# A change to a kernel

A Trainium2 kernel in raw Bass. Each change is traced through the code before it is run; then its result is given, and at the end why.

## The inputs

From the reference program:

~~~python
kernel_name = 'mk_xattn_ffn_d1_seqx_r2_e8ff2b'
~~~

The reference program's inputs, by name, type and shape:

~~~text
x: float32 [2, 2048, 512]
ctx_768: float32 [2, 77, 384]
L0_xattn_Wq: float32 [512, 1024]
L0_xattn_Wk: float32 [384, 1024]
L0_xattn_Wv: float32 [384, 1024]
L0_xattn_Wout: float32 [1024, 512]
L0_xattn_bout: float32 [512]
L0_ffn_W_r: float32 [512, 512]
L0_ffn_W_k: float32 [512, 512]
L0_ffn_W_v: float32 [512, 512]
L0_ffn_mu_r: float32 [512]
L0_ffn_mu_k: float32 [512]
~~~

## The kernel

This version passes the check below. Parts that the changes do not touch are left out, as marked.

~~~python
from contextlib import ExitStack
import concourse.bass as bass
from concourse import mybir
F32 = mybir.dt.float32
F32R = mybir.dt.float32r
ALU = mybir.AluOpType
ACT = mybir.ActivationFunctionType
X = mybir.AxisListType.X
P = 128
Q = 32
HEADS = 8
STRETCH = 1.5
EPS = 1e-5
BANK = 512
def xattn_ffn(nc, x, ctx_768, Wq, Wk, Wv, Wout, bout, W_r, W_k, W_v, mu_r, mu_k, out):
    batches, seq, D = x.shape
    C = ctx_768.shape[2]
    J = ctx_768.shape[0] * ctx_768.shape[1]
# ... lines 19 to 21 left out
    DC = D // P
# ... lines 23 to 28 left out
    HPB = BANK // J
    HEAD_BANKS = [(b, min(b + HPB, HEADS)) for b in range(0, HEADS, HPB)]
    assert len(HEAD_BANKS) == 3 and GROUPS_PER_BATCH == 4
    SCALE = float(DH) ** -0.5
    HJ = HEADS * J
    QK = 2 * J
    FULL = QK // Q
    REST = QK - FULL * Q
    BLOCKS = FULL + 2
    WIDE = BLOCKS * Q
    HIGH1, ONE1 = QK, QK + REST
# ... lines 40 to 47 stand in the diff
    xt = x.rearrange("b s d -> (b s) d")
    yt = out.rearrange("b s d -> (b s) d")
    ctx_rows = ctx_768.rearrange("b s d -> (b s) d")
# ... lines 51 to 57 stand in the diff
        def size_of(shape):
            n = 4
            for s in shape[1:]:
                n *= s
            return -(-n // 32) * 32
        def sb(name, shape, dt=F32, at=None):
            offset = cursor[0] if at is None else at
            if at is None:
                cursor[0] += size_of(shape)
            assert offset + size_of(shape) <= nc.sbuf_top, (name, offset, size_of(shape), nc.sbuf_top)
            return nc.alloc_sbuf_tensor_at(name, shape, dt, offset=offset)
        A_hi = sb("A_hi", [P, DC, HJ], F32R)
# ... lines 70 to 79 stand in the diff
            WT[w] = (sb(f"W{w}T_hi", [P, DC, D], F32R), sb(f"W{w}T_lo", [P, DC, D], F32R))
        x_in = [sb(f"x_in{i}", [P, D]) for i in range(4)]
        normed = sb("normed", [P, D])
        normed2 = sb("normed2", [P, D])
        handed = sb("handed", [P, D])
# ... lines 85 to 92 left out
        at_pT = cursor[0]
        pT_hi = sb("pT_hi", [P, BLOCKS, P], F32R)
        at_pT_rows = cursor[0]
        pT = sb("pT", [P, BLOCKS, P])
        pT_lo = sb("pT_lo", [P, FULL, P], F32R, at=at_pT_rows)
        at_x2 = cursor[0]
        x2 = [sb(f"x2_{i}", [P, D]) for i in range(4)]
        at_mix = cursor[0]
# ... lines 101 to 106 left out
        at_act = cursor[0]
# ... lines 108 to 110 left out
        at_gate = cursor[0]
        gate = [sb(f"gate{i}", [P, D]) for i in range(2)]
        delta = [sb(f"delta{i}", [P, DC, P], at=at_gate + i * size_of([P, D])) for i in range(2)]
        at_xn2T = cursor[0]
# ... lines 115 to 133 left out
        inv_sum = sb("inv_sum", [P, HEADS])
        ctx_sum = sb("ctx_sum", [P, CC])
        ctx_shift = sb("ctx_shift", [P, CC])
        wq = sb("wq", [P, DC, inner], at=at_ffn_weights)
        wqT = sb("wqT", [P, HEADS, D], at=at_ffn_weights + size_of([P, DC, inner]))
# ... lines 139 to 145 stand in the diff
        ctx0 = sb("ctx0", [P, C], at=at)
        at += size_of([P, C])
# ... lines 148 to 168 stand in the diff
        T = [bank(f"ffn{i}") for i in range(3)]
        O = bank("attended")
        XB = bank("spare")
        def sem(name):
            return stack.enter_context(nc.semaphore(name))
# ... lines 174 to 176 left out
        wv_loaded, wout_loaded, mu_loaded = sem("wv_loaded"), sem("wout_loaded"), sem("mu_loaded")
# ... lines 178 to 183 left out
        early_loaded = sem("early_loaded")
        ctxT_turned, ctx_summed, ctx_shifted, ctxT_keys_ready, ctxT_ready = (
# ... lines 186 to 200 stand in the diff
            sem("xn_ready"))
        xn_stored, xn_handed = sem("xn_stored"), sem("xn_handed")
# ... lines 203 to 225 left out
        def is_tile(t):
            return not isinstance(t, int) or 0 <= t < TILES
# ... lines 228 to 247 left out
        def by_quarter(rows):
            return rows[:].rearrange("p (q c i) -> p c q i", q=4, i=Q)
        def head_columns(h):
            return h // 2, slice((h % 2) * J, (h % 2 + 1) * J)
        WQ_BANKS = T + [XB]
        A_BANKS = [S, T]
# ... lines 254 to 260 stand in the diff
            wk_rows = Wk.rearrange("(c p) n -> p c n", p=P)
            wq_rows = Wq.rearrange("(c p) n -> p c n", p=P)
# ... lines 263 to 265 left out
            sp.dma_start(ctx1[:], ctx_rows[P:J, :]).then_inc(ctx_loaded, 16)
            for b, (h0, h1) in enumerate(HEAD_BANKS):
                sp.dma_start(wk[:, :, h0 * P:h1 * P], wk_rows[:, :, h0 * P:h1 * P]).then_inc(wk_loaded[b], 16)
                if b == 0:
                    sp.dma_start(x_in[0][:], xt[0:P, :]).then_inc(x_loaded[0], 16)
            for i in range(4):
                cols = slice(2 * i * P, 2 * (i + 1) * P)
                sp.dma_start(wq[:, :, cols], wq_rows[:, :, cols]).then_inc(wq_loaded[i], 16)
            sp.dma_start(x_in[1][:], xt[P:2 * P, :]).then_inc(x_loaded[1], 16)
            load_rows(wv, Wv, wv_loaded)
            sp.dma_start(x_in[2][:], xt[2 * P:3 * P, :]).then_inc(x_loaded[2], 16)
            load_rows(wout, Wout, wout_loaded)
# ... lines 278 to 310 stand in the diff
            def hand(dram, t, landed):
                rows = dram[bass.ds(t * P, P), :].rearrange("(r i) (q k) -> q i r k", i=Q, q=4)
                for q in range(4):
                    sp.dma_start(handed[q * Q:(q + 1) * Q, :].rearrange("i (r k) -> i r k", r=4), rows[q]
# ... lines 315 to 336 left out
            def hand_x2(t):
                sp.wait_ge(xn2_stored, 16 * (t + 1))
                if not begun(t - 1):
                    sp.wait_ge(x_turned, 5)
                elif begun(t - 2) and is_tile(t + 3):
                    sp.wait_ge(x_turned, t + 4)
                else:
                    sp.wait_ge(xn2T_ready, t)
                hand(x2_dram, t, xn2_handed)
# ... lines 346 to 351 left out
            def step(g, s):
# ... lines 353 to 358 left out
                if is_tile(t + 3):
                    hand_x(t + 3)
                if is_tile(t + 2):
                    store_probs(t + 2)
                if is_tile(t + 4) and is_tile(t):
# ... lines 364 to 392 stand in the diff
            store_x2(0)
            hand_probs(2)
            hand_x2(0)
# ... lines 396 to 406 left out
        def _(te):
            def three_passes(psum, left, right, first, last):
                te.matmul(psum, left[0], right[0], start=first, stop=False)
                te.matmul(psum, left[0], right[1], start=False, stop=False)
                return te.matmul(psum, left[1], right[0], start=False, stop=last)
            def turn_x(t):
                te.wait_ge(xn_ready, t + 1)
                if begun(t - 1):
                    te.wait_ge(xT_ready, t)
                rows = normed2 if t else normed
                for c in range(DC):
                    last = te.transpose(O[:, c * P:(c + 1) * P], rows[:, c * P:(c + 1) * P], identity[:])
                last.then_inc(x_turned, 1)
            def scores(t):
                te.wait_ge(xT_ready, t + 1)
                for b, (h0, h1) in enumerate(HEAD_BANKS):
                    if begun(t - 1):
                        te.wait_ge(exp_done, 3 * t + b - 2)
                    n0, n1 = h0 * J, h1 * J
                    for c in range(DC):
                        last = three_passes(S[b][:, 0:n1 - n0], (xT_hi[:, c, :], xT_lo[:, c, :]),
                                            (A_hi[:, c, n0:n1], A_lo[:, c, n0:n1]), c == 0, c == DC - 1)
                    last.then_inc(scores_done, 1)
            def attend(t):
                if begun(t - 1):
                    te.wait_ge(x2_ready, t)
                for g, (c0, c1) in enumerate(P_GROUPS):
# ... lines 434 to 440 stand in the diff
                    te.wait_ge(packed_ready, 2)
                te.matmul(O[:], pT_hi[:, FULL, :], B_packed[:, 0, :], start=False, stop=False)
                last = te.matmul(O[:], pT_hi[:, FULL + 1, :], B_packed[:, 1, :], start=False, stop=True)
                last.then_inc(attended, 1)
            def ffn_rows(bank, parts, j, weights, ready=None):
                for c in range(DC):
                    if ready and c % 2 == 0:
                        te.wait_ge(ready[0], ready[1] + c // 2)
                    rows = tuple(p[:, c, j * P:(j + 1) * P] for p in parts)
                    last = three_passes(bank[:], rows, tuple(w[:, c, :] for w in weights), c == 0, c == DC - 1)
                return last
            def gate_rows(q, j):
                if begun(q - 1) or j:
                    te.wait_ge(gate_ready, 2 * q + j)
                te.wait_ge(mixed_split["r"], 2 * q + j + 1)
                ffn_rows(T[0], (mixed_hi["r"], mixed_lo["r"]), j, WT["r"]).then_inc(r_done, 1)
            def key_columns(q):
                te.wait_ge(mixed_split["k"], 2 * q + 2)
                for j in range(2):
                    if begun(q - 1):
                        te.wait_ge(gated, 2 * q + j - 1)
                    for m in (2 * j, 2 * j + 1):
                        for c in range(DC):
                            cols = tuple(w[:, c, m * P:(m + 1) * P] for w in WT["k"])
                            last = three_passes(T[1 + j][:, (m % 2) * 2 * P:(m % 2 + 1) * 2 * P], cols,
                                                (mixed_hi["k"][:, c, :], mixed_lo["k"][:, c, :]),
                                                c == 0, c == DC - 1)
                    last.then_inc(k_done, 1)
            def value_rows(q, j):
                te.wait_ge(square_ready, 2 * q + j + 1)
                ffn_rows(T[1 + j], (act_hi, act_lo), j, WT["v"], (act_split, 2 * q + 1)).then_inc(kv_done, 1)
            def turn_weights(chunks):
                for n in chunks:
                    w, c = "krv"[n // DC], n % DC
# ... lines 475 to 480 stand in the diff
                    last.then_inc(W_turned, 1)
            def step(g, s):
                t, q, half = place(g, s)
                if is_tile(t + 2):
                    scores(t + 2)
                if is_tile(t):
                    attend(t)
                if is_pair(q) and half == 0:
                    gate_rows(q, 0)
                    key_columns(q)
                if is_pair(q) and half == 1:
# ... lines 492 to 505 stand in the diff
                te.transpose(XB[:, c * J:c * J + P], ctx0[:, c * P:(c + 1) * P], identity[:])
                last = te.transpose(XB[:, c * J + P:(c + 1) * J], ctx1[:, c * P:(c + 1) * P],
                                    identity[0:J - P, 0:J - P])
            last.then_inc(ctxT_turned, 1)
            te.wait_ge(ctxT_keys_ready, 1)
            for b, (h0, h1) in enumerate(HEAD_BANKS):
                te.wait_ge(wk_loaded[b], 16)
                for h in range(h0, h1):
                    for c in range(CC):
                        last = te.matmul(S[b][:, (h - h0) * J:(h - h0 + 1) * J], wk[:, c, h * P:(h + 1) * P],
                                         ctxT_keys[:, c, :], start=(c == 0), stop=(c == CC - 1))
                last.then_inc(keys_done, 1)
            for h in range(HEADS):
# ... lines 519 to 524 left out
                for c in range(DC):
                    last = te.transpose(WQ_BANKS[h % len(WQ_BANKS)][:, c * P:(c + 1) * P],
                                        wq[:, c, h * P:(h + 1) * P], identity[:])
                last.then_inc(wq_turned, 1)
            turn_x(0)
            for c in range(DC):
                if c >= 2:
                    te.wait_ge(A_ready, 3 * (c - 1))
                for b, (h0, h1) in enumerate(HEAD_BANKS):
                    if c == 0:
                        te.wait_ge(kT_ready, b + 1)
                        te.wait_ge(wqT_even_ready, (h1 + 1) // 2)
                        te.wait_ge(wqT_odd_ready, h1 // 2)
                    if c == 1 and b == 0:
                        te.wait_ge(wqT_even_ready, HEADS // 2)
                        te.wait_ge(wqT_odd_ready, HEADS // 2)
                    for h in range(h0, h1):
# ... lines 542 to 571 stand in the diff
            copy = nc.scalar.copy
            def x_norm(t, slot):
                act_e.wait_ge(shift1_ready, t + 1)
                if begun(t - 3):
                    act_e.wait_ge(xn_stored, 16 * (t - 2))
                elif begun(t - 2):
                    act_e.wait_ge(x_turned, 1)
                to = x_view((normed, normed2)[t]) if turned_by_pe(t) else by_quarter(normed)
                rows = x_in[slot] if slot is not None else x_early
                rows = x_view(rows) if turned_by_pe(t) else in_quarters(rows)
                nc.scalar.activation(to, rows, ACT.Identity, bias=shift1[:], scale=rstd1[:]).then_inc(xn_ready, 1)
            def x2_norm(t, slot):
                act_e.wait_ge(shift2_ready, t + 1)
                if begun(t - 1):
                    act_e.wait_ge(xn2_stored, 16 * t)
                else:
                    act_e.wait_ge(x_turned, 2)
                nc.scalar.activation(by_quarter(normed2), in_quarters(x2[slot]), ACT.Identity, bias=shift2[:],
                                     scale=rstd2[:]).then_inc(xn2_ready, 1)
            def x_hi(t):
                act_e.wait_ge(x_turned, t + 1)
                if begun(t - 1):
                    act_e.wait_ge(scores_done, 3 * t)
                copy(xT_hi[:], x_view(O) if turned_by_pe(t) else xT[:]).then_inc(xT_hi_ready, 1)
# ... lines 596 to 606 left out
            def normalise_early(t):
                act_e.wait_ge(inv_ready, 2 * t + 1)
                for h in range(EARLY):
                    q, cols = head_columns(h)
                    last = nc.scalar.mul(probs[:, q, cols], probs[:, q, cols], inv_sum[:, h:h + 1])
                last.then_inc(normalised_early, 1)
            def pack_hi(t):
                act_e.wait_ge(normalised_early, t + 1)
                act_e.wait_ge(normalised_late, t + 1)
                rest = probs[:, :, FULL * Q:QK]
                copy(probs_high[:, :, HIGH1:HIGH1 + REST], rest)
                copy(probs_high[:, :, HIGH2:HIGH2 + REST], rest).then_inc(high_ready, 1)
            def probs_hi(t, g):
                c0, c1 = P_GROUPS[g]
                if g == 0:
                    act_e.wait_ge(probs_turned, t + 1)
                    if begun(t - 1):
                        act_e.wait_ge(attended, t)
                copy(pT_hi[:, c0:c1, :], pT[:, c0:c1, :]).then_inc(pT_hi_ready, 1)
# ... lines 626 to 635 left out
            def squares(q, j):
# ... lines 637 to 642 left out
                act_e.wait_ge(relu_ready, 2 * q + j + 1)
                nc.scalar.activation(a, a, ACT.Square).then_inc(square_ready, 1)
            def open_gate(q, half, t):
                act_e.wait_ge(r_done, 2 * q + half + 1)
                if is_tile(t - 1):
                    act_e.wait_ge(mixed_ready["r"], t)
                else:
                    act_e.wait_ge(out_ready, 2 * q - 1 + half)
                nc.scalar.activation(gate[half][:], T[0][:], ACT.Tanh, scale=0.5).then_inc(gate_ready, 1)
            def weights_hi(n):
                w, c = "krv"[n // DC], n % DC
                act_e.wait_ge(W_turned, n + 1)
                if w == "v":
# ... lines 656 to 675 stand in the diff
                    squares(q, 1)
                    squares_hi(q)
                if is_tile(t + 3):
                    x_norm(t + 3, (s + 3) % 4)
                if is_tile(t + 2):
# ... lines 681 to 699 left out
            act_e.wait_ge(ctxT_keys_ready, 1)
            copy(ctxT[:], XB[:, 0:CC * J].rearrange("p (c j) -> p c j", j=J)).then_inc(ctxT_ready, 1)
            for b, (h0, h1) in enumerate(HEAD_BANKS):
                act_e.wait_ge(keys_done, b + 1)
# ... lines 704 to 706 left out
            for h in range(0, HEADS, 2):
                act_e.wait_ge(wq_turned, h + 1)
                copy(wqT[:, h, :], WQ_BANKS[h % len(WQ_BANKS)][:]).then_inc(wqT_even_ready, 1)
            for c in range(DC):
                for b, (h0, h1) in enumerate(HEAD_BANKS):
                    act_e.wait_ge(A_done, 3 * c + b + 1)
# ... lines 713 to 769 stand in the diff
            mixed_high("k", 0, 0)
            mixed_high("r", 0, 0)
# ... lines 772 to 777 stand in the diff
            v = nc.vector
            def low_part(dst, value, hi):
                return v.tensor_tensor(dst, value, hi.bitcast(F32), ALU.subtract)
            def statistics(rows, raw, stats, raw_ready, stats_ready, t):
                v.bn_stats(raw[:], rows[:]).then_inc(raw_ready, 1)
# ... lines 783 to 785 left out
            def x_statistics(t, slot, loads):
                if slot is None:
                    dve.wait_ge(early_loaded, 16)
                else:
                    dve.wait_ge(x_loaded[slot], 16 * loads)
                if begun(t - 1):
                    dve.wait_ge(shift1_ready, t)
                statistics(x_in[slot] if slot is not None else x_early, raw1, stats1, raw1_ready, stats1_ready, t)
# ... lines 794 to 797 left out
            def x_turn(t):
                dve.wait_ge(xn_handed, 64 * (t - 1))
                dve.wait_ge(scores_done, 3 * t)
                turn_blocks(xT[:], handed[:], DC).then_inc(x_turned, 1)
            def x_lo(t):
                dve.wait_ge(xT_hi_ready, t + 1)
                low_part(xT_lo[:], x_view(O) if turned_by_pe(t) else xT[:], xT_hi[:]).then_inc(xT_ready, 1)
# ... lines 805 to 809 left out
            def probs_turn(t):
                dve.wait_ge(probs_landed, 64 * (t + 1))
# ... lines 812 to 818 stand in the diff
                c1 = min(c1, FULL)
                dve.wait_ge(pT_hi_ready, 3 * t + g + 1)
                low_part(pT_lo[:, c0:c1, :], pT[:, c0:c1, :], pT_hi[:, c0:c1, :]).then_inc(pT_ready, 1)
            def maxima(t, b):
                h0, h1 = HEAD_BANKS[b]
                dve.wait_ge(scores_done, 3 * t + b + 1)
                v.tensor_reduce(neg_max[:, h0:h1], S[b][:, 0:(h1 - h0) * J].rearrange("p (h j) -> p h j", j=J),
                                X, ALU.max, negate=True).then_inc(max_ready, 1)
# ... lines 827 to 831 left out
            def normalise_late(t):
# ... lines 833 to 835 left out
                heads = probs[:, EARLY // 2, 0:QK].rearrange("p (h j) -> p h j", j=J)
                scale = inv_sum[:, EARLY:HEADS].unsqueeze(2).to_broadcast([P, HEADS - EARLY, J])
                v.tensor_tensor(heads, heads, scale, ALU.mult).then_inc(normalised_late, 1)
            def pack_lo(t):
                dve.wait_ge(high_ready, t + 1)
                rest = probs[:, :, FULL * Q:QK]
                low_part(rest, rest, probs_high[:, :, HIGH1:HIGH1 + REST]).then_inc(probs_ready, 1)
# ... lines 843 to 884 left out
            def open_values(q, j):
                dve.wait_ge(gate_ready, 2 * q + j + 1)
                dve.wait_ge(kv_done, 2 * q + j + 1)
                v.scalar_tensor_tensor(out=gate[j][:], in0=gate[j][:], scalar=1.0, in1=T[1 + j][:],
                                       op0=ALU.add, op1=ALU.mult).then_inc(gated, 1)
            def weights_lo(n):
                hi, lo = WT["krv"[n // DC]]
                bank = W_BANKS[n % len(W_BANKS)]
                dve.wait_ge(W_hi_ready, n + 1)
                if n // DC == 2:
                    v.scalar_tensor_tensor(out=lo[:, n % DC, :], in0=bank[:], scalar=0.5, in1=hi[:, n % DC, :].bitcast(F32),
# ... lines 896 to 913 stand in the diff
                v.scalar_tensor_tensor(out=B_packed[:, 1, :], in0=packed_high[:].bitcast(F32), scalar=high_rows[:],
                                       in1=packed_part[:], op0=ALU.mult, op1=ALU.add).then_inc(packed_ready, 1)
# ... lines 916 to 953 left out
            v.tensor_reduce(ctx_sum[:], ctx_view, X, ALU.add).then_inc(ctx_summed, 1)
# ... lines 955 to 958 left out
            for c in range(CC):
                last = v.tensor_scalar(ctxT_keys[:, c, :], ctx_view[:, c, :], STRETCH * SCALE, ctx_shift[:, c:c + 1],
                                       ALU.mult, ALU.add)
            last.then_inc(ctxT_keys_ready, 1)
            x_statistics(0, 0, 1)
# ... lines 964 to 969 stand in the diff
                    low_part(A_lo[:, c, h0 * J:h1 * J], A_BANKS[c % 2][b][:, 0:(h1 - h0) * J],
# ... lines 971 to 1029 stand in the diff
            x_turn(4)
            normalise_late(3)
            x_lo(4)
            pack_lo(3)
# ... lines 1034 to 1036 left out
            mixed_low("k", 0, 0)
            mixed_low("r", 0, 0)
            add_x(1, 0, 1)
# ... lines 1040 to 1045 stand in the diff
        def _(pool):
            gp = nc.gpsimd
            def inverse_root(stats, var, rstd, shift, stats_ready, var_ready, rstd_ready, shift_ready, norm_ready, n):
# ... lines 1049 to 1052 left out
                gp.tensor_scalar(var[:], stats[:, 1:2], EPS, 1.0, ALU.add, ALU.mult).then_inc(var_ready, 1)
                pool.wait_ge(var_ready, n + 1)
                gp.tensor_tensor(rstd[:], var[:], minus_half[:], ALU.pow).then_inc(rstd_ready, 1)
                pool.wait_ge(rstd_ready, n + 1)
                pool.nop(nofuse=True)
                gp.tensor_scalar(shift[:], stats[:, 0:1], rstd[:], -1.0, ALU.mult, ALU.mult).then_inc(shift_ready, 1)
# ... lines 1059 to 1064 left out
            def keep_halo(q, pick):
                pool.wait_ge(xn2T_ready, 2 * q + 2)
                pool.nop(nofuse=True)
                gp.tensor_copy(halo[:, :, 1:4], xn2T[:, :, 2 * P:2 * P + 1].to_broadcast([P, DC, 3])
                               ).then_inc(halo_kept, 1)
                pool.wait_ge(halo_kept, q + 1)
                pool.nop(nofuse=True)
                gp.tensor_copy(xn2T[:, :, 0:1], halo[:, :, bass.ds(pick, 1)]).then_inc(halo_ready, 1)
# ... lines 1073 to 1082 stand in the diff
                    output(q - 1, 1, (s + 1) % 4)
                if is_tile(t + 3):
# ... lines 1085 to 1091 left out
            gp.memset(identity[:], 0.0).then_inc(identity_zeroed, 1)
# ... lines 1093 to 1099 left out
            gp.memset(probs[:, :, ONE2:ONE2 + 1], 1.0).then_inc(consts_ready, 1)
            gp.memset(high_rows[:], 0.0).then_inc(rows_zeroed, 1)
            pool.wait_ge(rows_zeroed, 1)
            for q in range(4):
                last = gp.memset(high_rows[q * Q:q * Q + HIGH_ROWS, :], 1.0)
# ... lines 1105 to 1121 stand in the diff
            output(PAIRS - 1, 1, 3)
_INS = ["x", "ctx_768", "L0_xattn_Wq", "L0_xattn_Wk", "L0_xattn_Wv", "L0_xattn_Wout", "L0_xattn_bout",
# ... lines 1124 to 1140 left out
~~~

## The check

Each version is built for the chip and then run in the instruction-level simulator with its race detector on. The run must end, and the outputs must be finite and agree with the reference within bounds. A version can fail by a data race, a semaphore race, a deadlock, NaN or inf, wrong values, a read of memory that it has not written, or a refusal by the build. The simulator fills memory that was never written with NaN and refuses most reads of bytes that still belong to an earlier tile.

## Change 1, to the kernel above

~~~diff
--- before.py
+++ after.py
@@ -40,8 +40,9 @@
     HIGH2, ONE2 = ONE1 + 1, ONE1 + 1 + REST
     assert Q < 2 * REST + 1 < 2 * Q and ONE2 < WIDE and FULL == 9
     HIGH_ROWS = ONE1 + 1 - (FULL + 1) * Q
-    HALF = J // 2
-    assert J == 2 * HALF and HALF <= P
+    SPLIT = J // Q
+    FIRST = J - SPLIT * Q
+    assert 0 < FIRST < Q and Q - REST < REST
     P_GROUPS = [(0, 4), (4, 8), (8, BLOCKS)]
     EARLY = HEAD_BANKS[1][1]
     assert EARLY == 6
@@ -51,7 +52,6 @@
     x_dram = nc.dram_tensor("x_rows", (TILES * P, D), F32, kind="Internal").ap()
     p_dram = nc.dram_tensor("prob_rows", (TILES * P, 4 * WIDE), F32, kind="Internal").ap()
     x2_dram = nc.dram_tensor("x2_rows", (TILES * P, D), F32, kind="Internal").ap()
-    values_dram = nc.dram_tensor("value_rows", (HJ, D), F32, kind="Internal").ap()
     with ExitStack() as stack:
         base = -(-nc.sbuf_base // 64) * 64
         cursor = [base]
@@ -70,10 +70,8 @@
         A_lo = sb("A_lo", [P, DC, HJ], F32R)
         at_B = cursor[0]
         B_hi = sb("B_hi", [P, FULL, D], F32R)
-        at_B_rows = cursor[0]
-        B_rows = sb("B_rows", [P, BLOCKS, D])
-        B_lo = sb("B_lo", [P, FULL, D], F32R, at=at_B_rows)
-        B_packed = sb("B_packed", [P, 2, D], F32R, at=at_B_rows + size_of([P, FULL, D]))
+        B_lo = sb("B_lo", [P, FULL, D], F32R)
+        B_packed = sb("B_packed", [P, 2, D], F32R)
         at_ffn_weights = cursor[0]
         WT = {}
         for w in ("k", "r", "v"):
@@ -139,7 +137,7 @@
         at_raw = at_ffn_weights + 2 * size_of([P, DC, inner])
         raw_w = {"k": sb("raw_wk", [P, DC, D], at=at_raw),
                  "r": sb("raw_wr", [P, DC, D], at=at_raw + size_of([P, DC, D])),
-                 "v": sb("raw_wv", [P, DC, D], at=at_x2)}
+                 "v": sb("raw_wv", [P, DC, D], at=at_act)}
         at = at_B
         kT = sb("kT", [P, HEADS, J], at=at)
         at += size_of([P, HEADS, J])
@@ -148,21 +146,20 @@
         ctx1 = sb("ctx1", [J - P, C], at=at)
         at += size_of([P, C])
         wk = sb("wk", [P, CC, inner], at=at)
-        x_early = sb("x_early", [P, D], at=at)
         at += size_of([P, CC, inner])
         wv = sb("wv", [P, CC, inner], at=at)
         assert at + size_of([P, CC, inner]) <= at_ffn_weights
-        vT_hi = sb("vT_hi", [P, HEADS, J], F32R, at=at_pT)
-        vT_lo = sb("vT_lo", [P, HEADS, J], F32R, at=at_pT_rows)
-        staged = [sb(f"staged{h}", [P, 2, D], at=at_ffn_weights + h * size_of([P, 2, D])) for h in range(HEADS)]
+        vT = sb("vT", [P, HEADS, J], at=at_pT)
+        picked = sb("picked", [P, 4, 4, Q], at=at_pT_rows)
+        bias_rows = sb("bias_rows", [P, D], at=at_pT_rows + size_of([P, 4, 4, Q]))
+        x_early = sb("x_early", [P, D], at=at_x2 + 3 * size_of([P, D]))
         wout = sb("wout", [P, HEADS, D], at=at_mix)
-        wout_lo = sb("wout_lo", [P, HEADS, D], F32R, at=at_mix)
-        wout_hi = sb("wout_hi", [P, HEADS, D], F32R, at=at_mix + size_of([P, HEADS, D]))
-        assert at_mix + 2 * size_of([P, HEADS, D]) <= at_xn2T + size_of([P, DC, 2 * P + 1])
+        assert at_mix + size_of([P, HEADS, D]) <= at_act
         ctxT = sb("ctxT", [P, CC, J], at=at_probs_handed)
         ctxT_keys = sb("ctxT_keys", [P, CC, J], at=at_probs_handed + size_of([P, CC, J]))
-        packed_high = sb("packed_high", [P, D], F32R, at=at_mix)
-        packed_part = sb("packed_part", [P, D], at=at_mix + size_of([P, D]))
+        packed_high = sb("packed_high", [P, D], F32R, at=at_gate)
+        packed_part = sb("packed_part", [P, D], at=at_gate + size_of([P, D]))
+        packed_rows = sb("packed_rows", [P, D], at=at_xn2T)
         def bank(name):
             return stack.enter_context(nc.psum_tensor(name, [P, BANK], F32))
         S = [bank(f"scores{i}") for i in range(3)]
@@ -186,15 +183,14 @@
             sem("ctxT_turned"), sem("ctx_summed"), sem("ctx_shifted"), sem("ctxT_keys_ready"), sem("ctxT_ready"))
         keys_done, kT_ready, wq_turned = sem("keys_done"), sem("kT_ready"), sem("wq_turned")
         wqT_even_ready, wqT_odd_ready = sem("wqT_even_ready"), sem("wqT_odd_ready")
-        wout_hi_ready, wout_ready = sem("wout_hi_ready"), sem("wout_ready")
         A_done, A_hi_ready, A_ready = sem("A_done"), sem("A_hi_ready"), sem("A_ready")
-        values_done, vT_hi_ready, vT_ready = sem("values_done"), sem("vT_hi_ready"), sem("vT_ready")
-        B_done, staged_even, staged_odd = sem("B_done"), sem("staged_even"), sem("staged_odd")
-        B_stored = [sem(f"B_stored{i}") for i in range(4)]
-        B_cleared, B_loaded = sem("B_cleared"), sem("B_loaded")
-        B_hi_ready, B_even_ready, B_odd_ready = sem("B_hi_ready"), sem("B_even_ready"), sem("B_odd_ready")
-        packed_hi_ready, packed_lo_ready, packed_part_ready, packed_ready = (
-            sem("packed_hi_ready"), sem("packed_lo_ready"), sem("packed_part_ready"), sem("packed_ready"))
+        values_done, vT_ready = sem("values_done"), sem("vT_ready")
+        picked_cleared, picked_ready, bias_cleared, bias_loaded = (
+            sem("picked_cleared"), sem("picked_ready"), sem("bias_cleared"), sem("bias_loaded"))
+        B_done, B_hi_ready, B_ready = sem("B_done"), sem("B_hi_ready"), sem("B_ready")
+        packed_rows_ready, packed_hi_ready, packed_lo_ready, packed_part_ready, packed_ready = (
+            sem("packed_rows_ready"), sem("packed_hi_ready"), sem("packed_lo_ready"), sem("packed_part_ready"),
+            sem("packed_ready"))
         W_turned, W_hi_ready, W_ready = sem("W_turned"), sem("W_hi_ready"), sem("W_ready")
         raw1_ready, stats1_ready, var1_ready, rstd1_ready, shift1_ready, xn_ready = (
             sem("raw1_ready"), sem("stats1_ready"), sem("var1_ready"), sem("rstd1_ready"), sem("shift1_ready"),
@@ -254,7 +250,6 @@
         V_BANKS = [XB, T[0], T[1]]
         B_BANKS = [T[2], XB, T[0], T[1]]
         W_BANKS = [T[0], T[1], T[2], XB]
-        VALUE_LOADS = 16 * (5 * 4 + 2)
         block = stack.enter_context(nc.Block())
         @block.sync
         def _(sp):
@@ -278,33 +273,16 @@
             sp.dma_start(x_in[3][:], xt[3 * P:4 * P, :]).then_inc(x_loaded[3], 16)
             load_rows(raw_w["k"], W_k, ffn_loaded["k"])
             load_rows(raw_w["r"], W_r, ffn_loaded["r"])
-            sp.wait_ge(keys_done, 3)
             sp.dma_start(x_early[:], xt[4 * P:5 * P, :]).then_inc(early_loaded, 16)
             load_rows(raw_w["v"], W_v, ffn_loaded["v"])
             with nc.allow_non_contiguous_dma(reason="two vectors of 512 as columns"):
                 for w, src in (("k", mu_k), ("r", mu_r)):
                     sp.dma_start(mu[w][:], src.rearrange("(c p) -> p c", p=P)).then_inc(mu_loaded, 16)
             def load_bias():
-                sp.wait_ge(B_cleared, 1)
+                sp.wait_ge(bias_cleared, 1)
                 bias = bout.rearrange("(a d) -> a d", a=1)
                 for row in (ONE1 % Q, ONE2 % Q):
-                    sp.dma_start(B_rows[row:row + 1, FULL + 1, :], bias).then_inc(B_loaded, 16)
-            def store_values(heads):
-                for h in heads:
-                    sp.wait_ge(staged_even, h + 1)
-                    sp.wait_ge(staged_odd, h + 1)
-                    sp.dma_start(values_dram[h * J:(h + 1) * J, :].rearrange("(g p) d -> p g d", g=2),
-                                 staged[h][0:HALF, :, :]).then_inc(B_stored[h // 2], 16)
-            def load_values(q):
-                sp.wait_ge(B_stored[q], 32)
-                keys = values_dram[q * QK:(q + 1) * QK, :]
-                rest = keys[FULL * Q:QK, :]
-                sp.dma_start(B_rows[q * Q:(q + 1) * Q, 0:FULL, :], keys[0:FULL * Q, :].rearrange("(b i) d -> i b d", i=Q)
-                             ).then_inc(B_loaded, 16)
-                for to, first, n in ((FULL * Q, 0, REST), (HIGH1, 0, Q - REST), (HIGH1 + Q - REST, Q - REST, 2 * REST - Q),
-                                     (HIGH2, 0, REST)):
-                    row = q * Q + to % Q
-                    sp.dma_start(B_rows[row:row + n, to // Q, :], rest[first:first + n, :]).then_inc(B_loaded, 16)
+                    sp.dma_start(bias_rows[row:row + 1, :], bias).then_inc(bias_loaded, 16)
             def store_x(t):
                 sp.wait_ge(xn_ready, t + 1)
                 sp.dma_start(x_dram[bass.ds(t * P, P), :], normed[:]).then_inc(xn_stored, 16)
@@ -364,29 +342,21 @@
                     load_x(t + 4, s)
                 if is_tile(t):
                     store_x2(t)
+                if is_tile(t):
+                    hand_x2(t)
                 if is_tile(t + 2):
                     hand_probs(t + 2)
-                if is_tile(t):
-                    hand_x2(t)
+            load_bias()
             store_x(2)
             hand_x(2)
             sp.wait_ge(consts_ready, 1)
             store_probs(0)
-            store_values((0, 1, 2))
-            load_bias()
+            store_x(3)
             hand_probs(0)
-            load_values(0)
-            store_values((3, 4))
-            load_values(1)
-            store_values((5, 6))
-            load_values(2)
-            store_values((7,))
-            store_x(3)
-            load_values(3)
             hand_x(3)
             store_probs(1)
+            store_x(4)
             hand_probs(1)
-            store_x(4)
             hand_x(4)
             store_probs(2)
             load_x(4, 0)
@@ -434,7 +404,7 @@
                     te.wait_ge(pT_ready, 3 * t + g + 1)
                     for c in range(c0, min(c1, FULL)):
                         if isinstance(t, int) and t == 0:
-                            te.wait_ge(B_odd_ready if c % 2 else B_even_ready, c // 2 + 1)
+                            te.wait_ge(B_ready, c + 1)
                         three_passes(O[:], (pT_hi[:, c, :], pT_lo[:, c, :]), (B_hi[:, c, :], B_lo[:, c, :]),
                                      c == 0, False)
                 if isinstance(t, int) and t == 0:
@@ -475,6 +445,9 @@
                     te.wait_ge(ffn_loaded[w], 16)
                     if n >= len(W_BANKS):
                         te.wait_ge(W_ready, n - len(W_BANKS) + 1)
+                    if n == len(W_BANKS):
+                        te.wait_ge(B_ready, FULL)
+                        te.wait_ge(packed_ready, 2)
                     to = W_BANKS[n % len(W_BANKS)]
                     for m in range(DC):
                         last = te.transpose(to[:, m * P:(m + 1) * P], raw_w[w][:, m, c * P:(c + 1) * P], identity[:])
@@ -492,14 +465,27 @@
                     gate_rows(q, 1)
                     value_rows(q, 0)
                     value_rows(q, 1)
-            def values_out(heads):
-                for n in range(2 * heads[0], 2 * heads[-1] + 2):
-                    h, cols = n // 2, slice((n % 2) * HALF, (n % 2 + 1) * HALF)
-                    if n >= len(B_BANKS):
-                        te.wait_ge((staged_even, staged_odd)[n % 2], (n - len(B_BANKS)) // 2 + 1)
-                    last = three_passes(B_BANKS[n % len(B_BANKS)][0:HALF, :], (vT_hi[:, h, cols], vT_lo[:, h, cols]),
-                                        (wout_hi[:, h, :], wout_lo[:, h, :]), True, True)
-                    last.then_inc(B_done, 1)
+            def values_out(c):
+                bank = B_BANKS[c % len(B_BANKS)]
+                if c >= len(B_BANKS):
+                    n = c - len(B_BANKS)
+                    te.wait_ge(B_ready, n + 1)
+                for q in range(4):
+                    h = 2 * q if c < SPLIT else 2 * q + 1
+                    if c == SPLIT:
+                        cols = picked[:, q, 0, :]
+                    elif c < FULL:
+                        at = c * Q - (h % 2) * J
+                        cols = vT[:, h, at:at + Q]
+                    else:
+                        cols = picked[:, q, 2 + c - FULL, :]
+                    rows = bank[q * Q:(q + 1) * Q, :]
+                    last = te.matmul(rows, cols, wout[:, 2 * q if c == SPLIT else h, :], start=True, stop=c != SPLIT)
+                if c == SPLIT:
+                    for q in range(4):
+                        last = te.matmul(bank[q * Q:(q + 1) * Q, :], picked[:, q, 1, :], wout[:, 2 * q + 1, :],
+                                         start=False, stop=True)
+                last.then_inc(B_done, 1)
             te.wait_ge(identity_ready, 1)
             te.wait_ge(ctx_loaded, 32)
             for c in range(CC):
@@ -542,30 +528,33 @@
                         last = te.matmul(A_BANKS[c % 2][b][:, (h - h0) * J:(h - h0 + 1) * J],
                                          wqT[:, h, c * P:(c + 1) * P], kT[:, h, :], start=True, stop=True)
                     last.then_inc(A_done, 1)
-            te.wait_ge(A_ready, 3 * DC)
-            scores(0)
-            turn_x(1)
             te.wait_ge(wv_loaded, 16)
             te.wait_ge(ctxT_ready, 1)
             for b, (h0, h1) in enumerate(HEAD_BANKS):
+                if b:
+                    te.wait_ge(A_ready, 3 * (DC - 1) + b)
                 for h in range(h0, h1):
                     for c in range(CC):
                         last = te.matmul(V_BANKS[b][:, (h - h0) * J:(h - h0 + 1) * J], wv[:, c, h * P:(h + 1) * P],
                                          ctxT[:, c, :], start=(c == 0), stop=(c == CC - 1))
                 last.then_inc(values_done, 1)
-            te.wait_ge(wout_ready, 4)
+            te.wait_ge(A_ready, 3 * DC)
+            scores(0)
+            turn_x(1)
             te.wait_ge(vT_ready, 3)
-            values_out(range(0, HEADS))
-            te.wait_ge(staged_even, HEADS)
-            te.wait_ge(staged_odd, HEADS)
             turn_weights(range(0, 4))
             scores(1)
+            te.wait_ge(wout_loaded, 16)
+            te.wait_ge(picked_ready, 1)
+            te.wait_ge(W_ready, 4)
+            for c in range(BLOCKS):
+                values_out(c)
+            scores(2)
+            attend(0)
             turn_weights(range(4, 8))
-            scores(2)
-            turn_weights(range(8, 12))
-            attend(0)
             scores(3)
             attend(1)
+            turn_weights(range(8, 12))
             turns(te, step)
         @block.scalar
         def _(act_e):
@@ -656,20 +645,16 @@
                     nc.scalar.mul(WT[w][0][:, c, :], W_BANKS[n % len(W_BANKS)][:], 0.5).then_inc(W_hi_ready, 1)
                 else:
                     copy(WT[w][0][:, c, :], W_BANKS[n % len(W_BANKS)][:]).then_inc(W_hi_ready, 1)
-            def values_even():
-                for n in range(0, 2 * HEADS, 2):
-                    act_e.wait_ge(B_done, n + 1)
-                    copy(staged[n // 2][0:HALF, 0, :], B_BANKS[n % len(B_BANKS)][0:HALF, :]).then_inc(staged_even, 1)
             def values_hi(c):
-                if c == 0:
-                    act_e.wait_ge(B_loaded, VALUE_LOADS)
-                    act_e.wait_ge(xn_ready, 5)
+                act_e.wait_ge(B_done, c + 1)
+                bank = B_BANKS[c % len(B_BANKS)]
                 if c < FULL:
-                    copy(B_hi[:, c, :], B_rows[:, c, :]).then_inc(B_hi_ready, 1)
-                elif c == FULL:
-                    copy(B_packed[:, 0, :], B_rows[:, FULL, :]).then_inc(packed_ready, 1)
+                    copy(B_hi[:, c, :], bank[:]).then_inc(B_hi_ready, 1)
                 else:
-                    copy(packed_high[:], B_rows[:, FULL + 1, :]).then_inc(packed_hi_ready, 1)
+                    copy(B_packed[:, 0, :], bank[:]).then_inc(packed_ready, 1)
+            def packed_values_hi():
+                act_e.wait_ge(packed_rows_ready, 1)
+                copy(packed_high[:], packed_rows[:]).then_inc(packed_hi_ready, 1)
             def step(g, s):
                 t, q, half = place(g, s)
                 if is_pair(q) and half == 1:
@@ -713,57 +698,48 @@
                     copy(A_hi[:, c, h0 * J:h1 * J], A_BANKS[c % 2][b][:, 0:(h1 - h0) * J]).then_inc(A_hi_ready, 1)
                 if c == 0:
                     x_hi(0)
-            x_norm(1, 1)
+                if c == 1:
+                    x_norm(1, 1)
             x_norm(2, 2)
-            act_e.wait_ge(wout_loaded, 16)
-            for i in range(4):
-                copy(wout_hi[:, 2 * i:2 * i + 2, :], wout[:, 2 * i:2 * i + 2, :]).then_inc(wout_hi_ready, 1)
+            for b, (h0, h1) in enumerate(HEAD_BANKS):
+                act_e.wait_ge(values_done, b + 1)
+                copy(vT[:, h0:h1, :], V_BANKS[b][:, 0:(h1 - h0) * J].rearrange("p (h j) -> p h j", j=J)
+                     ).then_inc(vT_ready, 1)
             for b in range(3):
                 exponentials(0, b)
             x_hi(1)
-            for b, (h0, h1) in enumerate(HEAD_BANKS):
-                act_e.wait_ge(values_done, b + 1)
-                copy(vT_hi[:, h0:h1, :], V_BANKS[b][:, 0:(h1 - h0) * J].rearrange("p (h j) -> p h j", j=J)
-                     ).then_inc(vT_hi_ready, 1)
             normalise_early(0)
+            for n in range(0, 4):
+                weights_hi(n)
             pack_hi(0)
             x_norm(3, 3)
-            values_even()
-            for i in range(4):
-                act_e.wait_ge(B_stored[i], 32)
-            for n in range(0, 4):
+            for b in range(3):
+                exponentials(1, b)
+            for c in range(0, 2):
+                values_hi(c)
+            x_hi(2)
+            normalise_early(1)
+            for c in range(2, 5):
+                values_hi(c)
+            pack_hi(1)
+            x_norm(4, None)
+            for c in range(5, FULL + 1):
+                values_hi(c)
+            packed_values_hi()
+            for i in range(3):
+                probs_hi(0, i)
+            for b in range(3):
+                exponentials(2, b)
+            x_hi(3)
+            normalise_early(2)
+            pack_hi(2)
+            x2_norm(0, 0)
+            for i in range(3):
+                probs_hi(1, i)
+            for n in range(4, 8):
                 weights_hi(n)
             for b in range(3):
-                exponentials(1, b)
-            x_hi(2)
-            normalise_early(1)
-            act_e.wait_ge(B_done, 2 * HEADS)
-            for i in range(3):
-                probs_hi(0, i)
-            pack_hi(1)
-            for n in range(4, 8):
-                weights_hi(n)
-            x_norm(4, None)
-            for c in range(0, 4):
-                values_hi(c)
-            exponentials(2, 0)
-            for c in range(4, 8):
-                values_hi(c)
-            exponentials(2, 1)
-            for c in range(8, BLOCKS):
-                values_hi(c)
-            exponentials(2, 2)
-            x_hi(3)
-            normalise_early(2)
-            for n in range(8, 12):
-                weights_hi(n)
-            pack_hi(2)
-            for i in range(3):
-                probs_hi(1, i)
-            exponentials(3, 0)
-            x2_norm(0, 0)
-            exponentials(3, 1)
-            exponentials(3, 2)
+                exponentials(3, b)
             x_hi(4)
             normalise_early(3)
             pack_hi(3)
@@ -772,6 +748,8 @@
             x2_norm(1, 1)
             for i in range(3):
                 probs_hi(2, i)
+            for n in range(8, 12):
+                weights_hi(n)
             turns(act_e, step)
         @block.vector
         def _(dve):
@@ -812,7 +790,7 @@
                 if begun(t - 1):
                     dve.wait_ge(attended, t)
                 else:
-                    dve.wait_ge(B_done, 2 * HEADS)
+                    dve.wait_ge(packed_rows_ready, 1)
                 turn_blocks(pT[:], probs_handed[:].rearrange("p r k -> p (r k)"), BLOCKS).then_inc(probs_turned, 1)
             def probs_lo(t, g):
                 c0, c1 = P_GROUPS[g]
@@ -896,18 +874,18 @@
                                            op0=ALU.mult, op1=ALU.subtract).then_inc(W_ready, 1)
                 else:
                     low_part(lo[:, n % DC, :], bank[:], hi[:, n % DC, :]).then_inc(W_ready, 1)
-            def values_odd():
-                for n in range(1, 2 * HEADS, 2):
-                    dve.wait_ge(B_done, n + 1)
-                    v.tensor_copy(staged[n // 2][0:HALF, 1, :], B_BANKS[n % len(B_BANKS)][0:HALF, :]
-                                  ).then_inc(staged_odd, 1)
             def values_lo(c):
                 dve.wait_ge(B_hi_ready, c + 1)
-                low_part(B_lo[:, c, :], B_rows[:, c, :], B_hi[:, c, :]).then_inc(B_even_ready, 1)
+                low_part(B_lo[:, c, :], B_BANKS[c % len(B_BANKS)][:], B_hi[:, c, :]).then_inc(B_ready, 1)
             def pack_values():
+                dve.wait_ge(bias_loaded, 32)
+                dve.wait_ge(B_done, BLOCKS)
+                v.tensor_tensor(packed_rows[:], B_BANKS[(FULL + 1) % len(B_BANKS)][:], bias_rows[:], ALU.add
+                                ).then_inc(packed_rows_ready, 1)
+            def pack_values_lo():
                 dve.wait_ge(packed_hi_ready, 1)
                 dve.wait_ge(rows_marked, 1)
-                low_part(packed_part[:], B_rows[:, FULL + 1, :], packed_high[:]).then_inc(packed_lo_ready, 1)
+                low_part(packed_part[:], packed_rows[:], packed_high[:]).then_inc(packed_lo_ready, 1)
                 dve.wait_ge(packed_lo_ready, 1)
                 v.tensor_scalar(packed_part[:], packed_part[:], low_rows[:], None, ALU.mult).then_inc(packed_part_ready, 1)
                 dve.wait_ge(packed_part_ready, 1)
@@ -964,6 +942,7 @@
             for h in range(1, HEADS, 2):
                 dve.wait_ge(wq_turned, h + 1)
                 v.tensor_copy(wqT[:, h, :], WQ_BANKS[h % len(WQ_BANKS)][:]).then_inc(wqT_odd_ready, 1)
+            x_statistics(1, 1, 1)
             for c in range(DC):
                 for b, (h0, h1) in enumerate(HEAD_BANKS):
                     dve.wait_ge(A_hi_ready, 3 * c + b + 1)
@@ -971,59 +950,48 @@
                              A_hi[:, c, h0 * J:h1 * J]).then_inc(A_ready, 1)
                 if c == 0:
                     x_lo(0)
-            x_statistics(1, 1, 1)
             x_statistics(2, 2, 1)
-            for i in range(4):
-                dve.wait_ge(wout_hi_ready, i + 1)
-                low_part(wout_lo[:, 2 * i:2 * i + 2, :], wout[:, 2 * i:2 * i + 2, :],
-                         wout_hi[:, 2 * i:2 * i + 2, :]).then_inc(wout_ready, 1)
-                if i < 3:
-                    maxima(0, i)
+            x_statistics(3, 3, 1)
+            for b in range(3):
+                maxima(0, b)
             inverse_early(0)
             normalise_late(0)
             x_lo(1)
-            for b, (h0, h1) in enumerate(HEAD_BANKS):
-                dve.wait_ge(vT_hi_ready, b + 1)
-                low_part(vT_lo[:, h0:h1, :], V_BANKS[b][:, 0:(h1 - h0) * J].rearrange("p (h j) -> p h j", j=J),
-                         vT_hi[:, h0:h1, :]).then_inc(vT_ready, 1)
-            x_statistics(3, 3, 1)
-            pack_lo(0)
-            values_odd()
-            x_statistics(4, None, 1)
             for n in range(0, 4):
                 weights_lo(n)
+            pack_lo(0)
+            x_statistics(4, None, 1)
             for b in range(3):
                 maxima(1, b)
+            x_turn(2)
             inverse_early(1)
-            x_turn(2)
+            for c in range(0, 2):
+                values_lo(c)
             normalise_late(1)
             x_lo(2)
+            for c in range(2, 5):
+                values_lo(c)
+            pack_lo(1)
+            for c in range(5, FULL):
+                values_lo(c)
+            pack_values()
             probs_turn(0)
+            pack_values_lo()
             for i in range(3):
                 probs_lo(0, i)
-            pack_lo(1)
-            for n in range(4, 8):
-                weights_lo(n)
-            for c in range(0, 4, 2):
-                values_lo(c)
-            maxima(2, 0)
-            for c in range(4, 8, 2):
-                values_lo(c)
-            maxima(2, 1)
-            values_lo(8)
-            pack_values()
-            maxima(2, 2)
+            for b in range(3):
+                maxima(2, b)
             inverse_early(2)
             x_turn(3)
             normalise_late(2)
             x_lo(3)
-            for n in range(8, 12):
-                weights_lo(n)
             pack_lo(2)
             add_x(0, 0, 0)
             probs_turn(1)
             for i in range(3):
                 probs_lo(1, i)
+            for n in range(4, 8):
+                weights_lo(n)
             for b in range(3):
                 maxima(3, b)
             inverse_early(3)
@@ -1040,6 +1008,8 @@
             probs_turn(2)
             for i in range(3):
                 probs_lo(2, i)
+            for n in range(8, 12):
+                weights_lo(n)
             turns(dve, step)
             open_values(PAIRS - 1, 1)
         @block.gpsimd
@@ -1073,10 +1043,18 @@
             def output(q, j, slot):
                 pool.wait_ge(gated, 2 * q + j + 1)
                 gp.tensor_tensor(x2[slot][:], gate[j][:], x2[slot][:], ALU.add).then_inc(out_ready, 1)
-            def values_lo(c):
-                pool.wait_ge(B_hi_ready, c + 1)
-                gp.tensor_tensor(B_lo[:, c, :], B_rows[:, c, :], B_hi[:, c, :].bitcast(F32), ALU.subtract
-                                 ).then_inc(B_odd_ready, 1)
+            def pick_columns():
+                pool.wait_ge(vT_ready, 3)
+                pool.wait_ge(picked_cleared, 1)
+                quarter = vT[:].rearrange("p (q h) j -> p q (h j)", q=4)
+                rest = quarter[:, :, FULL * Q:QK]
+                high1, high2 = HIGH1 - FULL * Q, HIGH2 - (FULL + 1) * Q
+                gp.tensor_copy(picked[:, :, 0, 0:FIRST], quarter[:, :, SPLIT * Q:J])
+                gp.tensor_copy(picked[:, :, 1, FIRST:Q], quarter[:, :, J:(SPLIT + 1) * Q])
+                gp.tensor_copy(picked[:, :, 2, 0:REST], rest)
+                gp.tensor_copy(picked[:, :, 2, high1:Q], rest[:, :, 0:Q - high1])
+                gp.tensor_copy(picked[:, :, 3, 0:REST - (Q - high1)], rest[:, :, Q - high1:REST])
+                gp.tensor_copy(picked[:, :, 3, high2:high2 + REST], rest).then_inc(picked_ready, 1)
             def step(g, s):
                 t, q, half = place(g, s)
                 if half == 0 and is_pair(q - 1):
@@ -1105,17 +1083,16 @@
             last.then_inc(high_marked, 1)
             pool.wait_ge(high_marked, 1)
             gp.tensor_scalar(low_rows[:], high_rows[:], -1.0, 1.0, ALU.mult, ALU.add).then_inc(rows_marked, 1)
+            gp.memset(picked[:], 0.0).then_inc(picked_cleared, 1)
+            gp.memset(bias_rows[:], 0.0).then_inc(bias_cleared, 1)
             x_root(0)
             x_root(1)
             x_root(2)
-            pool.wait_ge(values_done, 3)
-            gp.memset(B_rows[:, FULL + 1, :], 0.0).then_inc(B_cleared, 1)
             x_root(3)
+            pick_columns()
             x_root(4)
-            pool.wait_ge(B_done, 2 * HEADS)
+            pool.wait_ge(packed_lo_ready, 1)
             gp.memset(xn2T[:, :, 0:1], 0.0).then_inc(halo_zeroed, 1)
-            for c in range(1, FULL, 2):
-                values_lo(c)
             x2_root(0)
             x2_root(1)
             turns(pool, step)
~~~

### Trace

1. The diff, in order.
 - Constants: HALF goes; SPLIT and FIRST arrive. `values_dram` goes.
 - SBUF: B_rows goes; B_lo and B_packed get own space. raw_wv moves to at_act, x_early to x2[3]. vT becomes one F32 tile; picked, bias_rows and packed_rows are new; packed_high and packed_part move to the gate space. wout_hi and wout_lo go.
 - Semaphores: B_ready, picked_*, bias_* and packed_rows_ready replace the staging ones.
 - SP: the bias goes to bias_rows, and x stores and hands are reordered.
 - PE: B_ready waits, new `values_out(c)` on T[2], XB, T[0], T[1], and reordered prologue; `turn_weights(range(8, 12))` comes after `attend(1)`.
 - ACT and DVE: values_hi, values_lo, pack_values; `weights_hi(8..11)` and `weights_lo(8..11)` now come just before `turns`.
 - Pool: two memsets, pick_columns, and a halo wait on packed_lo_ready.

2. Constants. HPB = 3 and FULL = 9 put J between 144 and 159. The printed HALF assertion requires an even J; 154 is used as a sample. Then QK = 308, REST = 20, BLOCKS = 11, ONE1 = 328, HIGH2 = 329, ONE2 = 349, SPLIT = 4, FIRST = 26. `0 < 26 < 32` and `12 < 20` hold. `XB[:, 0:CC * J]` must fit 512 columns, so CC = 3.

3. Are the value rows right? c = 0..3 take head 2q at 0..127. c = 4 takes 26 columns from head 2q, zero padded, and 6 from head 2q+1, with `start=True` then `start=False` in the same quadrant. c = 5 starts at 160-154 = 6 and c = 8 at 102, ending at 134. The rest is 134..153. picked[2] holds rest[0:20], then rest[0:12] at 20; picked[3] holds rest[12:20] at 0..7 and rest at 9..28. Bias rows are 8 and 29. This matches the old loads. The four outputs start at partitions 0, 32, 64, 96; the Trainium skill's PSUM page makes has_written clearing per bank and quadrant, so the starts do not harm each other.

4. B banks. c = 4 reuses T[2] after `B_ready` 1; c = 10 uses T[0], last used by c = 6, and waits for B_ready 7. `values_lo(c)` follows `B_hi_ready` c+1, so ACT's read is covered too. pack_values reads T[0] after B_done 11, with bias_loaded at 32 from two DMAs. `n == 4` waits for B_ready 9 and packed_ready 2. Closed.

5. Aliases. B space is 18432 + 18432 + 4096 = 40960 B, as before. kT, contexts, wk and wv end at 32576; their PE readers precede B_done. picked and bias_rows take 4096 of pT's 5632 B; probs_turn(0) waits for packed_rows_ready, after B_done 11. vT is read before that too, by Pool through picked_ready and by PE. packed_rows is in xn2T; Pool's halo memset waits for packed_lo_ready, after ACT's read. These close. The sizes at at_act are left out; the printed assertion guards wout only.

6. Early banks. Values use XB, T[0], T[1]. The c = 3 A products lie in T; b = 1 waits for A_ready 10 and b = 2 for 11, exactly the reads of T[0] and T[1]. scores(0) waits for 12. turn_weights(0..3) follows vT_ready 3. No gap.

7. Could the order hang? x_norm(3) needs xn_stored 16, from store_x(2). x_norm(4) needs 32 from store_x(3), which now stands ahead of hand_probs(0) and needs probs(0) stored first; pack_lo(0) comes before values. values_hi(5) follows x_norm(4), and hand_probs(1) comes later. x_root(4) follows pick_columns, whose vT_ready is early. No cycle appears in printed lines.

8. Weight copies 8..11. Banks: n = 8 in T[0], 9 in T[1], 10 in T[2], 11 in XB. PE waits `W_ready, n - len(W_BANKS) + 1`, i.e. 5, 6, 7, 8. W_ready 9..12 has no wait in turn_weights. So who orders the next PE write of T[0] after the reads of n = 8?

9. The first step. Prologue has scores(0..3), attend(0) and attend(1), so `attend(t)` starts at t = 2. For q: `load_x(t + 4, s)` makes s = t mod 4, and `output(q - 1, 1, (s + 1) % 4)` at half 0 writes tile 2q-1 in slot t+1 mod 4, so t = 2q + 2. Hence t = 2 has q = 0, half 0: PE runs scores(4), attend(2), gate_rows(0, 0), key_columns(0).

10. gate_rows(0, 0) writes T[0]. Its gate_ready wait is skipped, since q-1 is not begun and j = 0. The other is `te.wait_ge(mixed_split["r"], 2 * q + j + 1)`, value 1. The body of mixed_low is left out, but its call `mixed_low("r", 0, 0)` is printed in the DVE prologue before `add_x(1, 0, 1)`, probs_turn(2), probs_lo(2, i), and only then `weights_lo(8..11)`. ACT likewise has mixed_high("r", 0, 0) and probs_hi(2, i) before `weights_hi(8)`. Value 1 is therefore reached before either read of T[0].

11. Do the waits just before it close this? scores(4) takes xT_ready 5 (x_lo(4), earlier) and exp_done 10..12 (exponentials(3), earlier). attend(2) takes x2_ready 2 (add_x(1), earlier) and pT_ready 7..9, the last from probs_lo(2, 2), immediately ahead of weights_lo(8) on DVE. PE order adds nothing about ACT or DVE reads. key_columns(0) waits for mixed_split["k"] 2, from DVE's step after weights_lo(11), so T[1] and T[2] are ordered; T[0] is not.

12. Before the change, the weight copies 8..11 came before probs_turn(1) on DVE and before probs_hi(1) on ACT, so attend(1)'s pT_ready wait implied their completion. The move removes that implication. ACT's read in weights_hi(8) and DVE's in `low` scalar_tensor_tensor (w = "v") against PE's start matmul on T[0] share a bank and all quadrants; the Trainium skill's PSUM page calls such overlap a collision.

13. Weighing. Layout, values and prologue waits close on the printed lines. The one fault is T[0] of n = 8, unordered on every schedule, though timing may keep the values intact. A race detector that goes by waits should report it, before any numeric check. The forecast is a data race; the residual doubt is in the hidden mixing bodies and at_act sizes.

Verdict before the run: it fails with a data race (chance of passing: 14 in 100).

### Result

The version failed with a data race.

~~~text
PsumBankConflict: PSUM bank conflict (core 0): PE WRITE(ffn0) and the earlier Activation READ(ffn0) both use PSUM bank 3, partitions 0-31, and nothing orders them: the earlier instruction is Activation instruction #130 and engine PE is only synchronized with Activation instructions through #129.
Prior Instruction I-2903 : ACT Activation wait:S[W_turned]>=9 out=[dt.float32r@WvT_hi_58_set:[[2048, 128], [1, 512]]] in=[dt.float32@ffn0_set:[[512, 128], [1, 512]], 0, 0.5, 0] func=ActivationFunctionType.Identity  update:S[W_hi_ready]++1
Current Instruction I-1354 :  PE Matmult wait:S[xr_split]>=1 out=[dt.float32@ffn0_set:[[512, 128], [1, 512]]] in=[dt.float32r@WrT_hi_56_set:[[2048, 128], [1, 512]], dt.float32r@xr_hi_84_set:[[1024, 128], [1, 128]]] start_tensor_calc=True stop_tensor_calc=False tile_size=(128, 128) tile_position=(0, 0) 
~~~

## Trying a fix

Steps 8 to 12 found this fault. The PE write of ffn0, held only by xr_split at 1, is the start matmul of `gate_rows(0, 0)`; the Activation read #130 is `weights_hi(8)`, started at W_turned 9. PE needs a `W_ready` wait before its first T[0] write; 12 also covers T[1] and T[2].

~~~diff
--- before.py
+++ after.py
@@ -423,4 +423,6 @@
                 if begun(q - 1) or j:
                     te.wait_ge(gate_ready, 2 * q + j)
+                else:
+                    te.wait_ge(W_ready, 3 * DC)
                 te.wait_ge(mixed_split["r"], 2 * q + j + 1)
                 ffn_rows(T[0], (mixed_hi["r"], mixed_lo["r"]), j, WT["r"]).then_inc(r_done, 1)
~~~

`W_ready` 12 follows every `weights_lo`, each after its `W_hi_ready`, so both engines' reads of T[0], T[1] and T[2] precede the first gate matmul. From PE, ACT and DVE need only work that stands ahead of this wait, such as the finished transposes, scores and `attend(1)`, to reach the count, so no cycle shows. The wait stands after `attend(2)`, leaving that order alone. The remaining risk is a second race in the left-out mixing bodies or aliases at `at_act`, which the first report may have hidden. Chance of passing: 80 in 100.

The patched version passed the check.

The run confirms that a PE wait for `W_ready` 12 clears the reported conflict and that no deadlock or other fault shows; the patched version was not run on a chip. The patch cures the fault and keeps the moved copies. It gives up overlap of the first gate matmuls with the last copies: count 9 would order T[0] alone. Whether T[1] and T[2] needed the higher count was not tested.

## Why change 1 failed

The rule that decides the case is that two engines must be ordered on a shared PSUM bank and quadrant; it is in the message and on the PSUM page of the Trainium skill. In the passing kernel the copies preceded `probs_hi(1, i)` and `probs_lo(1, i)`, so `attend(1)`'s `pT_ready` wait covered them. By that page an overlap on a chip raises an error and spoils reads; an early matmul could also overwrite the weights before they are copied.

The trace in hindsight. The decisive steps are 8 to 12. The message confirms the ACT read; the DVE read of T[0] is the same hole but is not named by it. Steps 10 and 11 rested on left-out mixing bodies, and the message settles the "r" one. The sizes at at_act in step 5 and the "k" order for T[1] and T[2] in step 11 rested on left-out lines too. The patched version's pass, with the same layout, speaks for the sizes. Its new wait also precedes `key_columns(0)`, so it leaves the original "k" order untested. CC = 3 in step 2 does not follow from the bank limit, which gives only CC at most 3; the end at 32576 in step 5 rests on it.

To carry over. When one engine's accesses to a PSUM bank are moved later past the work whose semaphore implied their completion, check the next access to that bank and quadrant by another engine, especially where its own reuse wait is skipped on the first trip of a loop.
